# A change to a kernel

A Trainium2 kernel in raw Bass. Each change is traced through the code before it is run; then its result is given, and at the end why.

## The inputs

The reference program's inputs, by name, type and shape:

~~~text
L0_attn_hidden_states: float32 [4, 1024, 128]
L0_attn_w_q: float32 [1024, 128]
L0_attn_w_k: float32 [256, 128]
L0_attn_w_v: float32 [256, 128]
L0_attn_w_o: float32 [128, 1024]
L0_attn_w_kgen: float32 [3, 128]
L0_attn_b_kgen: float32 [3]
L0_attn_w_conv: float32 [128, 1, 3]
L0_attn_b_conv: float32 [128]
L0_ffn_Wr: float32 [128, 8]
L0_ffn_br: float32 [8]
L0_ffn_W1: float32 [8, 128, 512]
L0_ffn_b1: float32 [8, 512]
L0_ffn_W2: float32 [8, 512, 128]
L0_ffn_b2: float32 [8, 128]
L1_attn_Wqkv: float32 [1536, 128]
L1_attn_Wo: float32 [128, 512]
L1_ffn_router_w: float32 [128, 16]
L1_ffn_router_b: float32 [16]
L1_ffn_w1: float32 [16, 128, 256]
L1_ffn_b1: float32 [16, 256]
L1_ffn_w2: float32 [16, 256, 128]
L1_ffn_b2: float32 [16, 128]
~~~

## The kernel

This version passes the check below. Parts that the changes do not touch are left out, as marked.

~~~python
from contextlib import ExitStack
import numpy as np
import concourse.bass as bass
from concourse import mybir
F32, BF16, F16, U32 = (mybir.dt.float32, mybir.dt.bfloat16, mybir.dt.float16, mybir.dt.uint32)
ALU = mybir.AluOpType
ACT = mybir.ActivationFunctionType
AX = mybir.AxisListType.X
P = 128
BANK = 512
START = 1
PLACES = 2
EPS = 1e-5
def gated_layers(nc, x_in, w_q, w_k, w_v, w_o, w_kgen, b_kgen, w_conv, b_conv,
                 wr0, br0, w1_0, b1_0, w2_0, b2_0, w_qkv, w_o1, wr1, br1, w1_1, b1_1, w2_1, b2_1,
                 pos_t, out):
    B, S, C = x_in.shape
    D = 64
    NH = w_q.shape[0] // D
    NKV = w_k.shape[0] // D
    REP = NH // NKV
    T = S // P
    NT = B * T
    HALF = T // 2
    NCH = S // D
# ... lines 26 to 30 left out
    SCALE = float(D) ** -0.5
    MASKED = -1e30
    F16_MAX = 65504.0
    names = [("q", w_q), ("k", w_k), ("v", w_v), ("o", w_o), ("qkv", w_qkv), ("o1", w_o1)]
    col, n = {}, 0
    for name, w in names:
        col[name] = n
        n += w.shape[0] * w.shape[1] // C
    WCOLS = n
    ctx = ExitStack()
    with ctx:
        def sb(name, shape, dt=F32):
            return ctx.enter_context(nc.sbuf_tensor(name, shape, dt))
        def sem(name):
            return ctx.enter_context(nc.semaphore(name))
        ps = ctx.enter_context(nc.psum_tensor("ps", [P, 8, BANK], F32))
        x_sb = sb("x_sb", [P, NT, C])
        xnt = sb("xnt", [P, B, S + 2])
        big1 = sb("big1", [P, 2, 8, BANK])
        big2 = sb("big2", [P, T, NH * D])
        wt = sb("wt", [P, WCOLS])
        hcur = sb("hcur", [P, S])
        hcur_odd = sb("hcur_odd", [P, S])
        big3 = sb("big3", [P, 8, BANK])
        kst = sb("kst", [P, NKV, S], F16)
        kst2 = sb("kst2", [P, NKV, S], F16)
        vbd = sb("vbd", [P, NKV, T, OC])
        qhi = [sb(f"qhi{i}", [P, S], F16) for i in range(2)]
        q2 = [sb(f"q2{i}", [P, S], F16) for i in range(2)]
        wq_dup = [sb(f"wq_dup{i}", [P, P]) for i in range(2)]
        wk_dup = sb("wk_dup", [P, NKV, P])
        spare = big3[:].rearrange("p a b -> p (a b)")
        weighted_sb = [spare[:, i * S:(i + 1) * S].rearrange("p (a b) -> p a b", b=D) for i in range(2)]
        ident = sb("ident", [P, P])
# ... lines 65 to 73 stand in the diff
        att_t = [sb(f"att_t{i}", [P, 8, P]) for i in range(2)]
        prod = [sb(f"prod{i}", [P, C]) for i in range(2)]
        stat = sb("stat", [P, 4, NT])
# ... lines 77 to 106 left out
        def named(*names):
            return [sem(name) for name in names]
# ... lines 109 to 114 left out
        dve_step, centered, squared, var_ready, std_ready, normed, xt_psum, xt_copied = named(
            "dve_step", "centered", "squared", "var_ready", "std_ready", "normed", "xt_psum", "xt_copied")
        ctx_ready, dyn_psum, sig_ready, gate_psum, route_psum, route_ready = named(
# ... lines 118 to 127 stand in the diff
            "pv_psum", "o_ready", "y_psum", "prod_ready", "x_ready")
        logits_psum, shifted, r_exp, share_ready, st_psum1, e_ready1 = named(
# ... lines 130 to 145 left out
        flat2 = big2[:].rearrange("p a b -> p (a b)")
# ... lines 147 to 176 left out
        PART_TILES = (0, 1, 2, HALF)
        UNITS = [[(0, blk) for blk in range(HALF)], [(1, blk) for blk in range(T)]]
# ... lines 179 to 185 stand in the diff
        w2e = experts[:, 1].rearrange("p b (n c) -> p b n c", c=C)
        b2e = att_t[0][0:1, 0:B, :]
# ... lines 188 to 221 stand in the diff
            eng.wait_ge(signal, tally[0])
        def each_head1(eng, b, do):
            with eng.Fori(0, NH1 // 2 - 1) as g:
                for p in range(2):
                    do(b * NH1 + g * 2 + p, g * 2 + p, p, 3)
            for p in range(2):
                do(b * NH1 + NH1 - 2 + p, NH1 - 2 + p, p, 1 - p)
# ... lines 229 to 236 left out
        def _(sp):
# ... lines 238 to 240 left out
            for name, w in names:
                dst = wraw[:, col[name]:col[name] + w.shape[0] * w.shape[1] // C]
# ... lines 243 to 252 left out
            sp.dma_start(wr0_sb[:], wr0).then_inc(small_loaded, 16)
            sp.dma_start(br0_sb[:], br0.rearrange("(a e) -> a e", a=1)).then_inc(small_loaded, 16)
            sp.dma_start(wr1_sb[:], wr1).then_inc(pos_loaded, 16)
            sp.dma_start(br1_sb[:], br1.rearrange("(a e) -> a e", a=1).to_broadcast([P, E1])).then_inc(pos_loaded, 16)
            sp.dma_start(b2_sb[:], b2_1).then_inc(pos_loaded, 16)
# ... lines 258 to 260 left out
            sp.wait_ge(var_ready, B)
            sp.wait_ge(route_ready, 1)
            for b in range(B):
                e = sp.value_load(route_idx[0:1, b, 0:1], min_val=0, max_val=E0 - 1)
                sp.dma_start(w1e[:, b, :], w1_0[e]).then_inc(expert_loaded[b], 16)
                sp.dma_start(w2e[:, b], w2_0[e].rearrange("(n p) c -> p n c", p=P)).then_inc(expert_loaded[b], 16)
# ... lines 267 to 273 stand in the diff
            sp.dma_start(up_w, w1_1.rearrange("e c f -> c e f")).then_inc(experts_loaded, 16)
            for f in range(F1 // P):
                sp.dma_start(down_w[:, :, f, :], w2_1[:, f * P:(f + 1) * P, :].rearrange("e p c -> p e c")).then_inc(experts_loaded, 16)
            for b in range(B):
                sp.wait_ge(x1_ready, (b + 1) * T)
                sp.dma_start(out[b].rearrange("(t p) c -> p t c", p=P),
                             x_sb[:, b * T:(b + 1) * T, :]).then_inc(stored, 16)
            sp.wait_ge(stored, 16 * B)
        @block.gpsimd
        def _(pool):
# ... lines 284 to 301 left out
            for kv in range(NKV):
                wk = wt[:, col["k"] + kv * D:col["k"] + (kv + 1) * D]
                nc.gpsimd.tensor_copy(wk_dup[:, kv, 0:D], wk)
                last = nc.gpsimd.tensor_copy(wk_dup[:, kv, D:P], wk)
            last.then_inc(wk_ready, 1)
            def permute(b):
                pool.wait_ge(conv_ready, b + 1)
                if b:
                    pool.wait_ge(v_psum, b * NKV)
                nc.gpsimd.tensor_copy(hperm.rearrange("p (u c r) -> p c u r", u=U, c=NCH),
                                      hcurs[b % 2][:].rearrange("p (c u r) -> p c u r", u=U, c=NCH)).then_inc(perm_ready, 1)
# ... lines 313 to 344 stand in the diff
            nc.gpsimd.memset(carry[:, :, 0:1], 0.0).then_inc(masks_ready, 1)
            pool.wait_ge(acc_ready, PLACES * 4 + NT // 4 * E1 * 4)
            chain(pool_step, nc.gpsimd.memset(kst2[D:P, 0:2, :], 0.0), pool, step)
            chain(pool_step, nc.gpsimd.memset(kst2[MROWS, 0:2, :], 1.0), pool, step)
# ... lines 349 to 366 left out
        def _(act):
# ... lines 368 to 389 left out
            def gated(b):
                def hidden(u):
# ... lines 392 to 396 left out
                    act.wait_ge(f1_psum, b * U + u + 1)
                    nc.scalar.activation(hmids[b % 2][:, f, half * BANK:(half + 1) * BANK], ps[:, 4 + u % 2, :], ACT.Relu,
                                         bias=b1e[:, b, f:f + 1]).then_inc(f1_ready, 1)
                def gate_tile(t):
                    act.wait_ge(f2_psum, (b - 1) * T + t + 1)
                    nc.scalar.activation(g_all[:, (b - 1) * T + t, :], ps[:, 2 + t % 2, 0:C], ACT.Silu).then_inc(g_ready, 1)
                for i in range(U):
                    if b < B:
                        hidden(i)
                    if b > 0:
# ... lines 407 to 481 stand in the diff
                act.wait_ge(xt_copied, B * W1B + (b + 1) * W1B)
                nc.scalar.copy(x_hi[:, b * S:(b + 1) * S], xnt[:, b, 1:S + 1]).then_inc(x_hi_ready, 1)
# ... lines 484 to 486 left out
            nc.scalar.copy(up_hi, up_w).then_inc(w_hi_ready, 1)
            nc.scalar.copy(down_hi, down_w).then_inc(w_hi_ready, 1)
            for u in range(NT // 4):
# ... lines 490 to 492 left out
                nc.scalar.copy(att_t[u % 2][0:E1, 0:4, :].rearrange("p a b -> p (a b)"), ps[0:E1, u % 2, :]).then_inc(ct_ready, 1)
# ... lines 494 to 509 left out
            with act.Fori(0, B) as b:
# ... lines 511 to 513 left out
                def leading(H, p, i):
                    which, half = PARTS[i]
                    cols = slice(half * BANK, (half + 1) * BANK)
# ... lines 517 to 522 left out
                def max_rows1(H, p, half):
                    act.wait_ge(mt1_psum, START + H * 2 + half + 1)
                    for t in range(HALF):
                        c0 = half * BANK + t * P
                        last = nc.scalar.copy(q2[p][MROWS, c0:c0 + P], mt_ps[32 * t:32 * t + 32, :])
                    last.then_inc(mt1_ready, 1)
                def exps1(H, units, tiles_done=None):
                    for half, blk in units:
# ... lines 531 to 534 left out
                        c0 = unit_cols(half, blk)
# ... lines 536 to 560 left out
        def _(dve):
# ... lines 562 to 568 left out
            def do(ins):
                chain(dve_step, ins, dve, step)
            dve.wait_ge(ident_ready, 1)
            do(nc.vector.tensor_copy(ident_h[:], ident[:]))
            do(nc.vector.tensor_reduce(row_chunk[:], ident[:].rearrange("p (s c) -> p c s", c=16), AX, ALU.add))
            nc.vector.tensor_copy(ident_f16[:], ident[:])
            for i in range(2):
                nc.vector.tensor_reduce(chunk_rows[:, i * 16:(i + 1) * 16], ident[:].rearrange("p (c r) -> p c r", c=16), AX,
                                        ALU.add)
# ... lines 578 to 586 stand in the diff
            def norm_dve(L):
                bs = lambda b: slice(b * T, (b + 1) * T)
                for b in range(B):
                    if L == 0:
                        dve.wait_ge(x_loaded[b], 16)
                    do(nc.vector.tensor_reduce(stat[:, 0, bs(b)], x_sb[:, bs(b), :], AX, ALU.add))
                    do(nc.vector.tensor_scalar(stat[:, 1, bs(b)], stat[:, 0, bs(b)], 1.0 / C, None, ALU.mult))
                    nc.vector.tensor_tensor(xn[:, bs(b), :], x_sb[:, bs(b), :], wide(stat[:, 1, bs(b)], C),
                                            ALU.subtract).then_inc(centered, 1)
# ... lines 596 to 624 left out
            def convolve(b, k):
                wg, hc = lambda k: conv_wg[:, b, k:k + 1], hcurs[b % 2]
                if k == 0:
                    if b >= 2:
                        dve.wait_ge(perm_ready, b - 1)
                        dve.wait_ge(q_psum, (b - 1) * NH)
                    nc.vector.tensor_scalar(hc[:], xnt[:, b, 1:S + 1], wg(1), wg(3), ALU.mult,
                                            ALU.add).then_inc(conv_step, 1)
                else:
                    dve.wait_ge(conv_step, b * 2 + k)
                    first = 0 if k == 1 else 2
                    nc.vector.scalar_tensor_tensor(out=hc[:], in0=xnt[:, b, first:first + S], scalar=wg(first),
# ... lines 637 to 713 stand in the diff
                dve.wait_ge(x_hi_ready, b + 1)
                nc.vector.tensor_tensor(x_lo[:, b * S:(b + 1) * S], xnt[:, b, 1:S + 1], x_hi[:, b * S:(b + 1) * S],
                                        ALU.subtract).then_inc(x_lo_ready, 1)
# ... lines 717 to 723 left out
            nc.vector.tensor_tensor(rt[0], rt[0], wide(row, E1), ALU.subtract).then_inc(shifted, 1)
# ... lines 725 to 758 left out
            def chunk(k, more):
                for e in range(E1):
# ... lines 761 to 763 left out
                    for t in range(4):
# ... lines 765 to 767 left out
                        dst = whole if e == E1 - 1 else acc[:, t, :]
# ... lines 769 to 778 left out
            with dve.Fori(0, B) as b:
                nc.vector.tensor_copy(hcur[:], xnt[:, b, 1:S + 1]).then_inc(h1_ready, 1)
                def add_positions(H, i):
                    which, half = PARTS[i]
                    cols = slice(half * BANK, (half + 1) * BANK)
# ... lines 784 to 787 left out
                def rest(H, p, i):
                    which, half = PARTS[i]
                    cols = slice(half * BANK, (half + 1) * BANK)
# ... lines 791 to 849 left out
        def _(pe):
# ... lines 851 to 884 left out
            def gated(b):
# ... lines 886 to 894 left out
                def gate_tile(t):
                    n, hm = (b - 1) * T + t, hmids[(b - 1) % 2]
                    if t == 0:
                        pe.wait_ge(f1_ready, b * U)
# ... lines 899 to 903 left out
                    nc.tensor.matmul(ps[:, 2 + t % 2, 0:C], ones_row[:], b2e[:, b - 1, :], start=False,
                                     stop=True).then_inc(f2_psum, 1)
                for i in range(U):
                    if b < B:
                        hidden(i)
                    if b > 0:
# ... lines 910 to 965 stand in the diff
                    pe.wait_ge(q_ready, h + 1)
# ... lines 967 to 1066 stand in the diff
            tile = lambda n: xnt[:, n // T, 1 + n % T * P:1 + (n % T + 1) * P]
            for n in range(NT):
                last = nc.tensor.matmul(ps[:, 6, n * E1:(n + 1) * E1], tile(n), wr1_sb[:], start=True, stop=True)
# ... lines 1070 to 1091 left out
            def up(k, e, wait=True):
                for f in range(F1 // P):
                    if wait:
                        pe.wait_ge(up_ready, (k * E1 + e) * 2 + f - 3)
                    dst = ps[:, 2 * (e % 2) + f, :]
# ... lines 1097 to 1101 left out
            def down(k, e):
# ... lines 1103 to 1105 left out
                for t in range(4):
                    dst = ps[:, 4 + e % 2, t * C:(t + 1) * C]
# ... lines 1108 to 1128 left out
            with pe.Fori(0, B) as b:
                pe.wait_ge(h1_ready, b + 1)
                for t in range(T):
                    if t >= 2:
                        pe.wait_ge(v1_ready, b * T + t - 1)
                    wv = wt[:, col["qkv"]:col["qkv"] + NH1 * 3 * D].rearrange("p (h d) -> p h d", h=NH1)
# ... lines 1135 to 1159 left out
                def turned_scores1(H, p, units, first=False):
                    for half, blk in units:
                        u = H * NU + unit_index(half, blk)
                        c0 = unit_cols(half, blk)
# ... lines 1164 to 1266 left out
~~~

## The check

Each version is built for the chip and then run in the instruction-level simulator with its race detector on. The run must end, and the outputs must be finite and agree with the reference within bounds. A version can fail by a data race, a semaphore race, a deadlock, NaN or inf, wrong values, a read of memory that it has not written, or a refusal by the build. The simulator fills memory that was never written with NaN and refuses most reads of bytes that still belong to an earlier tile.

## Change 1, to the kernel above

~~~diff
--- before.py
+++ after.py
@@ -65,9 +65,8 @@
         ident_h = sb("ident_h", [P, P], BF16)
         row_chunk = sb("row_chunk", [P, 16])
         ident_f16 = sb("ident_f16", [P, P], F16)
-        negm = [sb(f"negm_{i}", [P, HALF, 16]) for i in range(2)]
-        mhls = [sb(f"mhl{i}", [P, HALF, 32], F16) for i in range(2)]
-        mhl = mhls[0]
+        negm = [sb(f"negm_{i}", [P, HALF, 32]) for i in range(2)]
+        mhl = sb("mhl", [P, HALF, 32], F16)
         chunk_rows = sb("chunk_rows", [P, 32])
         row_chunks = sb("row_chunks", [P, 4, P])
         zinv = sb("zinv", [P, P])
@@ -118,10 +117,10 @@
             "ctx_ready", "dyn_psum", "sig_ready", "gate_psum", "route_psum", "route_ready")
         conv_ready, conv_step = named("conv_ready", "conv_step")
         f1_psum, f1_ready, f2_psum, g_ready = named("f1_psum", "f1_ready", "f2_psum", "g_ready")
-        wk_ready, perm_ready, k_psum, k_hi, k_ready, v_psum, v_ready, q_psum, q_hi, q_ready = named(
-            "wk_ready", "perm_ready", "k_psum", "k_hi", "k_ready", "v_psum", "v_ready", "q_psum", "q_hi", "q_ready")
-        s_psum, s_max, mhi_ready, m_ready, mt_psum, mt_ready = named(
-            "s_psum", "s_max", "mhi_ready", "m_ready", "mt_psum", "mt_ready")
+        wk_ready, perm_ready, k_psum, k_hi, k_ready, v_psum, v_ready, q_psum, q_copied, q_hi, q_ready = named(
+            "wk_ready", "perm_ready", "k_psum", "k_hi", "k_ready", "v_psum", "v_ready", "q_psum", "q_copied", "q_hi",
+            "q_ready")
+        s_psum, s_max, mt_psum, mt_ready = named("s_psum", "s_max", "mt_psum", "mt_ready")
         st_psum, e_ready, sum_step, sum_ready, z_psum, zinv_ready, zb_psum, p_ready = named(
             "st_psum", "e_ready", "sum_step", "sum_ready", "z_psum", "zinv_ready", "zb_psum", "p_ready")
         pv_psum, o_ready, y_psum, prod_ready, x_ready = named(
@@ -179,7 +178,10 @@
         xn = big1[:].rearrange("p a b c -> p (a b c)")[:, 0:NT * C].rearrange("p (t c) -> p t c", c=C)
         sq = big1[:].rearrange("p a b c -> p (a b c)")[:, NT * C:2 * NT * C].rearrange("p (t c) -> p t c", c=C)
         wraw = big2[:].rearrange("p a b -> p (a b)")[:, 0:WCOLS]
-        outs = flat2.rearrange("p (f q) -> p f q", f=NH // 2)
+        fourth_region = flat2[:, 0:T * BANK].rearrange("p (u q) -> p u q", q=BANK)
+        V = flat2[:, T * BANK:T * BANK + NKV * T * D].rearrange("p (g u d) -> p g u d", g=NKV, d=D)
+        outs = flat2[:, 12 * BANK:14 * BANK].rearrange("p (a q) -> p a q", a=2)
+        q_whole = flat2[:, 14 * BANK:16 * BANK].rearrange("p (a q) -> p a q", a=2)
         hmids = [w.rearrange("p (f t) -> p f t", f=F0 // P) for w in (spare, flat2[:, 0:F0 // P * S])]
         experts = flat1[:, NT * C:NT * C + 2 * B * F0].rearrange("p (w b f) -> p w b f", w=2, b=B)
         w1e = experts[:, 0]
@@ -188,34 +190,38 @@
         g_all = vbd[:].rearrange("p k t c -> p (k t c)")[:, 0:NT * C].rearrange("p (t c) -> p t c", c=C)
         hcurs = [hcur, hcur_odd]
         hperm = pos2
-        V = kst[:, 2:4, :].rearrange("p a b -> p (a b)").bitcast(F32).rearrange("p (a u d) -> p a u d", a=2, d=D)
-        q_whole = kst2[:, 2:4, :].rearrange("p a b -> p (a b)").bitcast(F32).rearrange("p (a q) -> p a q", a=2)
-        sums = [w[:].rearrange("p (a f) c -> p a (f c)", a=2) for w in att_t]
+        sums = [w[:].rearrange("p f c -> p (f c)")[:, 0:BANK] for w in att_t]
         SLOTS = B * NH * 2
         U = S // P
         MROWS = slice(D, D + 32)
         mt_ps = ps[:, 7, :].bitcast(F16)[:, 0:P]
+        turned = ps[:, 7, 0:P]
+        z_ps = ps[:, 7, P:2 * P]
         s_ps = ps[:, 0:2, :].rearrange("p a b -> p (a b)")
         W1B = S // BANK
         def wide(ap, n):
             shape = list(ap.shape) + [n]
             return ap.unsqueeze(len(ap.shape)).to_broadcast(shape)
         def head_of(h):
-            pair = h // 4 % (NH // 2)
-            return h // (2 * NH), 2 * pair + h % 2, pair // (REP // 2), h // 2 % 2
-        def group_of(h):
-            return h // (4 * REP // 2)
+            pair = h // 2 % (NH // 2)
+            return h // (4 * NH // 2), 2 * pair + h % 2, pair // (REP // 2), h // NH % 2
         def weights_of(h):
-            return big1[:, 1] if h % 2 else (big1[:, 0], big3[:])[h // 2 % 2]
+            return (big1[:, 0], big1[:, 1], big3[:], fourth_region)[h % 4]
         def q_place(h):
             return h % 4 // 2, slice(h % 2 * BANK, (h % 2 + 1) * BANK)
-        def key_part(h):
-            return h % 8 - 4 if h % 8 in (4, 5) and 0 <= h // 8 + 1 < B * NKV else None
-        def takes_values(h):
-            return h % 8 == 6 and 0 <= h // 8 + 1 < B * NKV
-        def output_tiles(h):
-            b, o = h // (2 * NH) - 1, h % (2 * NH)
-            return (b, 2 * o) if o < HALF and 0 <= b < B else None
+        SHARED = {1: ("key", 2, 1), 3: ("value", 1, 0), 5: ("key", 3, 0), 7: ("key", 3, 1), 9: ("value", 2, 0),
+                  11: ("value", 3, 0), 21: ("key", 0, 0), 23: ("key", 0, 1), 25: ("key", 1, 0), 27: ("key", 1, 1),
+                  29: ("value", 0, 0), 31: ("key", 2, 0)}
+        def shared_of(h):
+            if h % (2 * NH) not in SHARED:
+                return None
+            what, g, i = SHARED[h % (2 * NH)]
+            b = h // (2 * NH) + (1 if h % (2 * NH) > NH else 0)
+            return (what, b, g, i) if 0 <= b < B else None
+        def pair_asked(h):
+            return h // 2 + 2 if h % 2 == 0 and 0 <= h // 2 + 2 < SLOTS // 2 else None
+        def pair_left(h):
+            return h // 2 - 2 if 0 <= h // 2 - 2 < SLOTS // 2 else None
         def chain(signal, ins, eng, tally):
             tally[0] += 1
             ins.then_inc(signal, 1)
@@ -267,7 +273,7 @@
                 sp.dma_start(b1e[:, b, :], b1_0[e].rearrange("(n p) -> p n", p=P),
                              allow_slow_non_contiguous=True).then_inc(expert_loaded[b], 16)
                 sp.dma_start(b2e[:, b, :], b2_0[e].rearrange("(a c) -> a c", a=1)).then_inc(expert_loaded[b], 16)
-            sp.wait_ge(x_ready, B * T)
+            sp.wait_ge(x_ready, B * 2)
             sp.dma_start(pos2[0:D, :], pos_t).then_inc(pos_loaded, 16)
             sp.dma_start(pos2[D:P, :], pos_t).then_inc(pos_loaded, 16)
             sp.wait_ge(xt_psum, 2 * B * W1B)
@@ -313,32 +319,29 @@
             def q_rest(h):
                 i, cols = q_place(h)
                 pool.wait_ge(q_hi, h + 1)
+                if h >= 4:
+                    pool.wait_ge(st_psum, (h - 3) * U)
                 nc.gpsimd.tensor_tensor(q2[i][0:D, cols], q_whole[0:D, h % 2], qhi[i][0:D, cols],
                                         ALU.subtract).then_inc(q_ready, 1)
-            def sum_units(h):
+            def sum_units(h, units):
                 e, w = weights_of(h), sums[h % 2]
-                if h >= 2:
-                    pool.wait_ge(z_psum, h - 1)
-                pool.wait_ge(e_ready, h * U + 4)
-                nc.gpsimd.tensor_tensor(w, e[:, 0:2], e[:, 2:4], ALU.add).then_inc(sum_step, 1)
-                pool.wait_ge(e_ready, h * U + 6)
-                pool.wait_ge(sum_step, h * 4 + 1)
-                nc.gpsimd.tensor_tensor(w, w, e[:, 4:6], ALU.add).then_inc(sum_step, 1)
-                pool.wait_ge(sum_step, h * 4 + 2)
-                nc.gpsimd.tensor_tensor(w[:, 0], w[:, 0], w[:, 1], ALU.add).then_inc(sum_step, 1)
-                pool.wait_ge(e_ready, h * U + 7)
-                pool.wait_ge(sum_step, h * 4 + 3)
-                nc.gpsimd.tensor_tensor(w[:, 0], w[:, 0], e[:, 6], ALU.add).then_inc(sum_step, 1)
-                pool.wait_ge(e_ready, h * U + 8)
-                pool.wait_ge(sum_step, h * 4 + 4)
-                nc.gpsimd.tensor_tensor(w[:, 0], w[:, 0], e[:, 7], ALU.add).then_inc(sum_ready, 1)
+                for u in units:
+                    if u == 1 and h >= 2:
+                        pool.wait_ge(z_psum, h - 1)
+                    pool.wait_ge(e_ready, h * U + u + 1)
+                    if u > 1:
+                        pool.wait_ge(sum_step, h * (U - 2) + u - 1)
+                    last = nc.gpsimd.tensor_tensor(w, e[:, 0] if u == 1 else w, e[:, u], ALU.add)
+                    last.then_inc(sum_step if u < U - 1 else sum_ready, 1)
             permute(0)
             for h in range(-4, SLOTS):
-                if 0 <= h + 2 < SLOTS:
-                    q_rest(h + 2)
                 if h >= 0:
-                    sum_units(h)
-                if h > 0 and h % (2 * NH) == 2 * NH - 5 and h < SLOTS - 8:
+                    sum_units(h, range(1, 3))
+                if 0 <= h + 3 < SLOTS:
+                    q_rest(h + 3)
+                if h >= 0:
+                    sum_units(h, range(3, U))
+                if h % (2 * NH) == NH + 2 and h // (2 * NH) + 1 < B and h > 0:
                     permute(h // (2 * NH) + 1)
             pool.wait_ge(pv_psum, SLOTS // 2 * U)
             chain(pool_step, nc.gpsimd.memset(carry[:], 1.0), pool, step)
@@ -407,75 +410,76 @@
                         gate_tile(i)
             for b in range(B + 1):
                 gated(b)
+            def whole_queries(k):
+                act.wait_ge(q_psum, k + 1)
+                if k:
+                    act.wait_ge(q_ready, 2 * k)
+                    act.wait_ge(q_hi, 2 * k)
+                nc.scalar.mul(q_whole[0:D, 0], ps[0:D, 7, :], SCALE)
+                nc.scalar.mul(q_whole[0:D, 1], ps[D:P, 7, :], SCALE).then_inc(q_copied, 1)
             def q_leading(h):
                 i, cols = q_place(h)
-                rows = slice(h % 2 * D, (h % 2 + 1) * D)
-                act.wait_ge(q_psum, h // 2 + 1)
-                if h >= 2:
-                    act.wait_ge(q_ready, h - 1)
+                act.wait_ge(q_copied, h // 2 + 1)
                 if h >= 4:
+                    act.wait_ge(q_ready, h - 3)
                     act.wait_ge(st_psum, (h - 3) * U)
-                nc.scalar.mul(q_whole[0:D, h % 2], ps[rows, 6, :], SCALE)
-                nc.scalar.mul(qhi[i][0:D, cols], ps[rows, 6, :], SCALE)
-                nc.scalar.mul(qhi[i][D:P, cols], ps[rows, 6, :], SCALE).then_inc(q_hi, 1)
+                nc.scalar.copy(qhi[i][0:D, cols], q_whole[0:D, h % 2])
+                nc.scalar.copy(qhi[i][D:P, cols], q_whole[0:D, h % 2]).then_inc(q_hi, 1)
             def max_rows(h):
                 i, cols = q_place(h)
                 act.wait_ge(mt_psum, h + 1)
+                if h >= 4:
+                    act.wait_ge(st_psum, (h - 3) * U)
                 for t in range(HALF):
                     c0 = cols.start + t * P
-                    last = nc.scalar.copy(q2[i][MROWS, c0:c0 + P], mt_ps[32 * t:32 * t + 32, :])
+                    last = nc.scalar.mul(q2[i][MROWS, c0:c0 + P], turned[32 * t:32 * t + 32, :], 0.5)
                 last.then_inc(mt_ready, 1)
             def exps(h, units):
                 for u in units:
                     act.wait_ge(st_psum, h * U + u + 1)
-                    if h % 2 and h >= 3:
-                        act.wait_ge(pv_psum, (h // 2 - 1) * U + u + 1)
-                    if not h % 2 and h >= 4:
+                    if h >= 4:
                         act.wait_ge(pv_psum, (h // 2 - 2) * U + u + 1)
                     nc.scalar.activation(weights_of(h)[:, u, :], ps[:, 2 + u % 2, :], ACT.Exp).then_inc(e_ready, 1)
-            def copy_keys(h):
-                G, i = group_of(h) + 1, key_part(h)
-                cols = slice(i * BANK, (i + 1) * BANK)
-                act.wait_ge(k_psum, G * W1B + i + 1)
-                if i == 0 and G >= 2:
-                    act.wait_ge(st_psum, (G - 1) * 8 * U)
-                nc.scalar.copy(kst[:, G % 2, cols], ps[:, 7, :])
-                nc.scalar.copy(kst2[0:D, G % 2, cols], ps[0:D, 7, :]).then_inc(k_hi, 1)
-            def copy_values(h):
-                G = group_of(h) + 1
-                act.wait_ge(v_psum, G + 1)
-                if G >= 2:
-                    act.wait_ge(pv_psum, (G - 1) * 4 * U)
-                nc.scalar.copy(V[:, G % 2].rearrange("p u d -> p (u d)"), ps[:, 7, :]).then_inc(v_ready, 1)
+            def copy_shared(h):
+                what, b, g, i = shared_of(h)
+                if what == "key":
+                    cols = slice(i * BANK, (i + 1) * BANK)
+                    act.wait_ge(k_psum, (b * NKV + g) * W1B + i + 1)
+                    if b:
+                        act.wait_ge(st_psum, ((b - 1) * 2 * NH + NH + 4 * g + 4) * U)
+                    nc.scalar.copy(kst[:, g, cols], ps[:, 7, :])
+                    nc.scalar.copy(kst2[0:D, g, cols], ps[0:D, 7, :]).then_inc(k_hi, 1)
+                else:
+                    act.wait_ge(v_psum, b * NKV + g + 1)
+                    if b:
+                        act.wait_ge(pv_psum, ((b - 1) * NH + NH // 2 + 2 * g + 2) * U)
+                    nc.scalar.copy(V[:, g].rearrange("p u d -> p (u d)"), ps[:, 7, :]).then_inc(v_ready, 1)
             def output(k):
-                b, head, g, s_half = head_of(2 * k)
                 act.wait_ge(pv_psum, (k + 1) * U)
-                if b and k % NH == 0:
-                    act.wait_ge(y_psum, b * T - HALF)
-                if b and k % NH == 1:
-                    act.wait_ge(y_psum, b * T)
-                nc.scalar.mul(outs[:, head // 2, s_half * BANK:(s_half + 1) * BANK], ps[:, 4, :],
-                              1.0 / (NCH + 1e-9)).then_inc(o_ready, 1)
-            for h in range(-4, SLOTS + 2):
+                if k >= 2:
+                    act.wait_ge(y_psum, k - 1)
+                nc.scalar.mul(outs[:, k % 2], ps[:, 4, :], 1.0 / (NCH + 1e-9)).then_inc(o_ready, 1)
+            for h in range(-11, SLOTS + 4):
+                here = 0 <= h < SLOTS
+                if here:
+                    exps(h, range(0, 1))
                 if 0 <= h + 1 < SLOTS:
                     max_rows(h + 1)
-                if 0 <= h < SLOTS:
-                    exps(h, range(0, 3))
-                if key_part(h) is not None:
-                    copy_keys(h)
-                if takes_values(h):
-                    copy_values(h)
-                if 0 <= h < SLOTS:
-                    exps(h, range(3, 5))
-                if h % 2 and h >= 3:
-                    output((h - 3) // 2)
-                if 0 <= h < SLOTS:
-                    exps(h, range(5, 7))
-                if 0 <= h + 3 < SLOTS and h % 2:
+                if here:
+                    exps(h, range(1, 2))
+                if 0 <= h + 3 < SLOTS:
                     q_leading(h + 3)
-                if 0 <= h + 3 < SLOTS and not h % 2:
-                    q_leading(h + 3)
-                if 0 <= h < SLOTS:
+                if here:
+                    exps(h, range(2, 6))
+                if h % 2 == 0 and pair_left(h) is not None:
+                    output(pair_left(h))
+                if here:
+                    exps(h, range(6, 7))
+                if pair_asked(h) is not None:
+                    whole_queries(pair_asked(h))
+                if shared_of(h) is not None:
+                    copy_shared(h)
+                if here:
                     exps(h, range(7, 8))
             norm_act(1)
             for b in range(B):
@@ -578,9 +582,12 @@
             for j in range(4):
                 last = nc.vector.tensor_copy(row_chunks[:, j, :].rearrange("p (c r) -> p c r", c=16),
                                              wide(ident[:, 32 * j:32 * j + 16], P // 16))
+            for i in range(2):
+                last = nc.vector.memset(negm[i][:], 0.0)
             last.then_inc(chunks_ready, 1)
+            do(nc.vector.tensor_scalar(row_chunk[:], row_chunk[:], 2.0, None, ALU.mult))
             dve.wait_ge(zeros_ready, 1)
-            for kv in range(2):
+            for kv in range(NKV):
                 last = nc.vector.tensor_copy(kst2[MROWS, kv, :].rearrange("p (u c r) -> p u c r", u=U, c=NCH),
                                              wide(row_chunk[MROWS, :].unsqueeze(1).to_broadcast([32, U, NCH]), P // NCH))
             last.then_inc(spread_ready, 1)
@@ -637,77 +644,66 @@
                                                    in1=hc[:], op0=ALU.mult,
                                                    op1=ALU.add).then_inc(conv_step if k == 1 else conv_ready, 1)
             def keys_rest(h):
-                G, i = group_of(h) + 1, key_part(h)
+                what, b, g, i = shared_of(h)
+                if what != "key":
+                    return
                 cols = slice(i * BANK, (i + 1) * BANK)
-                dve.wait_ge(k_hi, G * W1B + i + 1)
-                nc.vector.tensor_tensor(kst[D:P, G % 2, cols], ps[D:P, 7, :], kst[D:P, G % 2, cols],
+                dve.wait_ge(k_hi, (b * NKV + g) * W1B + i + 1)
+                nc.vector.tensor_tensor(kst[D:P, g, cols], ps[D:P, 7, :], kst[D:P, g, cols],
                                         ALU.subtract).then_inc(k_ready, 1)
             def maxima(h, t):
                 dve.wait_ge(s_psum, h * HALF + t + 1)
                 if t == 0 and h >= 2:
-                    dve.wait_ge(m_ready, h - 1)
-                nc.vector.tensor_reduce(negm[h % 2][:, t, :], s_ps.rearrange("p (u c r) -> p c u r", u=U, c=NCH),
+                    dve.wait_ge(mt_psum, h - 1)
+                nc.vector.tensor_reduce(negm[h % 2][:, t, 0:16], s_ps.rearrange("p (u c r) -> p c u r", u=U, c=NCH),
                                         mybir.AxisListType.XY, ALU.max, negate=True).then_inc(s_max, 1)
-            def split_maxima(h):
-                hl = mhls[h % 2]
-                dve.wait_ge(s_max, (h + 1) * HALF)
-                if h >= 2:
-                    dve.wait_ge(mt_psum, h - 1)
-                nc.vector.tensor_scalar(hl[:, :, 0:16], negm[h % 2][:], F16_MAX, -F16_MAX, ALU.min,
-                                        ALU.max).then_inc(mhi_ready, 1)
-                dve.wait_ge(mhi_ready, h + 1)
-                nc.vector.tensor_tensor(hl[:, :, 16:32], negm[h % 2][:], hl[:, :, 0:16], ALU.subtract).then_inc(m_ready, 1)
             def invert(h):
                 dve.wait_ge(z_psum, h + 1)
                 if h:
                     dve.wait_ge(zb_psum, h)
-                nc.vector.reciprocal(zinv[:], ps[:, 5, 0:P]).then_inc(zinv_ready, 1)
+                nc.vector.reciprocal(zinv[:], z_ps).then_inc(zinv_ready, 1)
             def normalize(h, i):
                 e = weights_of(h)[:, 2 * i:2 * i + 2, :]
-                if i == 0:
-                    dve.wait_ge(zb_psum, h + 1)
+                dve.wait_ge(zb_psum, h + 1)
                 nc.vector.tensor_tensor(e, e, ps[:, 5, :].unsqueeze(1).to_broadcast([P, 2, BANK]),
                                         ALU.mult).then_inc(p_ready, 1)
-            def add_gated(h):
-                b, first = output_tiles(h)
-                for t in range(first, first + 2):
-                    n = b * T + t
-                    dve.wait_ge(y_psum, b * T + first + 2)
-                    nc.vector.tensor_tensor(prod[t % 2][:], ps[:, 7, t % 2 * C:(t % 2 + 1) * C], g_all[:, n, :],
-                                            ALU.mult).then_inc(prod_ready, 1)
-                    dve.wait_ge(prod_ready, n + 1)
-                    nc.vector.tensor_tensor(x_sb[:, n, :], x_sb[:, n, :], prod[t % 2][:], ALU.add).then_inc(x_ready, 1)
+            def add_gated(n):
+                tiles = slice(n * HALF, (n + 1) * HALF)
+                dve.wait_ge(y_psum, (n + 1) * NH // 2)
+                nc.vector.tensor_tensor(g_all[:, tiles, :], ps[:, 6, :].rearrange("p (t c) -> p t c", c=C),
+                                        g_all[:, tiles, :], ALU.mult).then_inc(prod_ready, 1)
+                dve.wait_ge(prod_ready, n + 1)
+                nc.vector.tensor_tensor(x_sb[:, tiles, :], x_sb[:, tiles, :], g_all[:, tiles, :], ALU.add).then_inc(x_ready, 1)
             for k in range(3):
                 convolve(0, k)
             dve.wait_ge(g_ready, NT)
-            for h in range(-4, SLOTS + 4):
-                more, late = 0 <= h + 2 < SLOTS, 0 <= h - 1 < SLOTS
+            for h in range(-11, SLOTS + 6):
+                more, late, later = 0 <= h + 2 < SLOTS, 0 <= h - 1 < SLOTS, 0 <= h - 2 < SLOTS
                 if more:
                     maxima(h + 2, 0)
+                if later:
+                    normalize(h - 2, 2)
+                if more:
+                    maxima(h + 2, 1)
                 if late:
                     invert(h - 1)
+                if later:
+                    normalize(h - 2, 3)
                 if more:
-                    maxima(h + 2, 1)
-                if key_part(h) is not None:
-                    keys_rest(h)
-                if output_tiles(h) is not None:
-                    add_gated(h)
+                    maxima(h + 2, 2)
+                if h % 2 and pair_left(h) is not None and pair_left(h) % (NH // 2) == NH // 2 - 1:
+                    add_gated(pair_left(h) // (NH // 2))
+                if 0 < h < SLOTS - 2 * NH and h % (2 * NH) in range(NH - 3, NH):
+                    convolve(h // (2 * NH) + 1, h % (2 * NH) - NH + 3)
                 if late:
                     normalize(h - 1, 0)
-                    normalize(h - 1, 1)
-                if more:
-                    maxima(h + 2, 2)
-                if late:
-                    normalize(h - 1, 2)
                 if more:
                     maxima(h + 2, 3)
+                if shared_of(h) is not None:
+                    keys_rest(h)
                 if late:
-                    normalize(h - 1, 3)
-                if more:
-                    split_maxima(h + 2)
-                if 0 < h < SLOTS - 8 and h % (2 * NH) in range(2 * NH - 8, 2 * NH - 5):
-                    convolve(h // (2 * NH) + 1, h % (2 * NH) - 2 * NH + 8)
-            dve.wait_ge(x_ready, B * T)
+                    normalize(h - 1, 1)
+            dve.wait_ge(x_ready, B * 2)
             norm_dve(1)
             do(nc.vector.memset(mhl[:], 0.0))
             for b in range(B):
@@ -910,56 +906,69 @@
                         gate_tile(i)
             for b in range(B + 1):
                 gated(b)
-            def project_keys(h):
-                G, i = group_of(h) + 1, key_part(h)
-                if i == 0:
-                    pe.wait_ge(perm_ready, G // NKV + 1)
+            def bank_free(h):
+                for s in (h - 1, h - 2):
+                    if pair_asked(s) is not None:
+                        pe.wait_ge(q_copied, pair_asked(s) + 1)
+                        break
+                for s in (h - 1, h - 2, h - 3, h - 4):
+                    if shared_of(s) is not None:
+                        what, b, g, i = shared_of(s)
+                        if what == "key":
+                            pe.wait_ge(k_ready, (b * NKV + g) * W1B + i + 1)
+                        else:
+                            pe.wait_ge(v_ready, b * NKV + g + 1)
+                        break
+            def bank_turned(h):
+                if 0 <= h + 1 < SLOTS:
+                    pe.wait_ge(mt_ready, h + 2)
+                if 0 <= h - 1 < SLOTS:
+                    pe.wait_ge(zinv_ready, h)
+            def project_shared(h):
+                what, b, g, i = shared_of(h)
+                bank_free(h)
+                bank_turned(h)
+                pe.wait_ge(perm_ready, b + 1)
+                if what == "key":
+                    nc.tensor.matmul(ps[:, 7, :], wk_dup[:, g, :], hperm[:, i * BANK:(i + 1) * BANK], start=True,
+                                     stop=True).then_inc(k_psum, 1)
                 else:
-                    pe.wait_ge(k_ready, G * W1B + 1)
-                nc.tensor.matmul(ps[:, 7, :], wk_dup[:, G % NKV, :], hperm[:, i * BANK:(i + 1) * BANK], start=True,
-                                 stop=True).then_inc(k_psum, 1)
-            def project_values(h):
-                G = group_of(h) + 1
-                wv = wt[:, col["v"] + G % NKV * D:col["v"] + (G % NKV + 1) * D]
-                for u in range(U):
-                    last = nc.tensor.matmul(ps[:, 7, u * D:(u + 1) * D], hperm[:, u * P:(u + 1) * P], wv, start=True,
-                                            stop=True)
-                last.then_inc(v_psum, 1)
-            def queries(k):
-                b, head, g, s_half = head_of(2 * k)
+                    wv = wt[:, col["v"] + g * D:col["v"] + (g + 1) * D]
+                    for u in range(U):
+                        last = nc.tensor.matmul(ps[:, 7, u * D:(u + 1) * D], hperm[:, u * P:(u + 1) * P], wv, start=True,
+                                                stop=True)
+                    last.then_inc(v_psum, 1)
+            def queries(h):
+                k = pair_asked(h)
+                b, head, g, half = head_of(2 * k)
+                bank_free(h)
+                bank_turned(h)
                 pe.wait_ge(conv_ready, b + 1)
-                if k:
-                    pe.wait_ge(q_hi, 2 * k)
-                nc.tensor.matmul(ps[:, 6, :], wt[:, col["q"] + head * D:col["q"] + (head + 2) * D],
-                                 hcurs[b % 2][:, s_half * BANK:(s_half + 1) * BANK], start=True,
+                nc.tensor.matmul(ps[:, 7, :], wt[:, col["q"] + head * D:col["q"] + (head + 2) * D],
+                                 hcurs[b % 2][:, half * BANK:(half + 1) * BANK], start=True,
                                  stop=True).then_inc(q_psum, 1)
             def scores(h, t):
-                G = group_of(h)
+                b, head, g, half = head_of(h)
                 i, cols = q_place(h)
                 if t == 0:
                     pe.wait_ge(q_hi, h + 1)
-                    pe.wait_ge(k_ready, (G + 1) * W1B)
+                    pe.wait_ge(k_ready, (b * NKV + g + 1) * W1B)
                 if h or t:
                     pe.wait_ge(s_max, h * HALF + t)
                 for c in range(W1B):
                     last = nc.tensor.matmul(ps[:, c, :], qhi[i][:, cols.start + t * P:cols.start + (t + 1) * P],
-                                            kst[:, G % 2, c * BANK:(c + 1) * BANK], start=True, stop=True)
+                                            kst[:, g, c * BANK:(c + 1) * BANK], start=True, stop=True)
                 last.then_inc(s_psum, 1)
             def turn_maxima(h):
-                pe.wait_ge(m_ready, h + 1)
+                pe.wait_ge(s_max, (h + 1) * HALF)
                 if h:
                     pe.wait_ge(mt_ready, h)
-                before = h - 2
-                if key_part(before) is not None:
-                    pe.wait_ge(k_ready, (group_of(before) + 1) * W1B + key_part(before) + 1)
-                if takes_values(before):
-                    pe.wait_ge(v_ready, group_of(before) + 2)
-                if output_tiles(before) is not None:
-                    b, first = output_tiles(before)
-                    pe.wait_ge(prod_ready, b * T + first + 2)
-                nc.tensor.transpose(mt_ps, mhls[h % 2][:].rearrange("p a b -> p (a b)"), ident_f16[:]).then_inc(mt_psum, 1)
+                if h >= 3:
+                    pe.wait_ge(zinv_ready, h - 2)
+                bank_free(h - 1)
+                nc.tensor.transpose(turned, negm[h % 2][:].rearrange("p a b -> p (a b)"), ident[:]).then_inc(mt_psum, 1)
             def turned_scores(h, u):
-                G = group_of(h)
+                g = head_of(h)[2]
                 i, cols = q_place(h)
                 if u == 0:
                     pe.wait_ge(mt_ready, h + 1)
@@ -967,100 +976,98 @@
                 if h * U + u >= 2:
                     pe.wait_ge(e_ready, h * U + u - 1)
                 dst = ps[:, 2 + u % 2, :]
-                nc.tensor.matmul(dst, kst[:, G % 2, u * P:(u + 1) * P], qhi[i][:, cols], start=True, stop=False)
-                nc.tensor.matmul(dst, kst2[:, G % 2, u * P:(u + 1) * P], q2[i][:, cols], start=False,
+                nc.tensor.matmul(dst, kst[:, g, u * P:(u + 1) * P], qhi[i][:, cols], start=True, stop=False)
+                nc.tensor.matmul(dst, kst2[:, g, u * P:(u + 1) * P], q2[i][:, cols], start=False,
                                  stop=True).then_inc(st_psum, 1)
             def sum_chunks(h):
                 pe.wait_ge(sum_ready, h + 1)
                 if h:
-                    pe.wait_ge(p_ready, h * 4)
+                    pe.wait_ge(zinv_ready, h)
+                bank_free(h + 1)
+                if h + 2 < SLOTS:
+                    pe.wait_ge(mt_ready, h + 3)
                 for j in range(4):
-                    last = nc.tensor.matmul(ps[32 * j:32 * j + 32, 5, 0:P], chunk_rows[:], sums[h % 2][:, 0, j * P:(j + 1) * P],
+                    last = nc.tensor.matmul(ps[32 * j:32 * j + 32, 7, P:2 * P], chunk_rows[:], sums[h % 2][:, j * P:(j + 1) * P],
                                             start=True, stop=True)
                 last.then_inc(z_psum, 1)
             def spread_inverse(h):
                 pe.wait_ge(zinv_ready, h + 1)
+                if h:
+                    pe.wait_ge(p_ready, h * 4)
                 for j in range(4):
                     last = nc.tensor.matmul(ps[:, 5, j * P:(j + 1) * P], row_chunks[:, j, :], zinv[:], start=True, stop=True)
                 last.then_inc(zb_psum, 1)
-            def products(k, units):
-                G = group_of(2 * k)
-                for u in units:
-                    if u == 0:
-                        pe.wait_ge(v_ready, G + 1)
-                        if k:
-                            pe.wait_ge(o_ready, k)
-                    if u % 2 == 0:
-                        pe.wait_ge(p_ready, (2 * k + 1) * 4 + u // 2 + 1)
-                    for m in range(2):
-                        last = nc.tensor.matmul(ps[m * D:(m + 1) * D, 4, :], V[:, G % 2, u, :],
-                                                weights_of(2 * k + m)[:, u, :], start=(u == 0), stop=(u == U - 1))
-                    last.then_inc(pv_psum, 1)
-            def project_output(h):
-                b, first = output_tiles(h)
-                pe.wait_ge(o_ready, (b + 1) * NH - (1 if first < HALF else 0))
-                pe.wait_ge(mt_ready, min(h + 2, SLOTS))
-                if first:
-                    pe.wait_ge(prod_ready, b * T + first)
-                for t in range(first, first + 2):
-                    for f in range(NH // 2):
-                        last = nc.tensor.matmul(ps[:, 7, t % 2 * C:(t % 2 + 1) * C], outs[:, f, t * P:(t + 1) * P],
-                                                wt[:, col["o"] + f * P:col["o"] + (f + 1) * P],
-                                                start=(f == 0), stop=(f == NH // 2 - 1))
-                    last.then_inc(y_psum, 1)
+            def products(k, u):
+                b, head, g, half = head_of(2 * k)
+                if u == 0:
+                    pe.wait_ge(v_ready, b * NKV + g + 1)
+                    if k:
+                        pe.wait_ge(o_ready, k)
+                pe.wait_ge(p_ready, (2 * k + 1) * 4 + u // 2 + 1)
+                for m in range(2):
+                    last = nc.tensor.matmul(ps[m * D:(m + 1) * D, 4, :], V[:, g, u, :], weights_of(2 * k + m)[:, u, :],
+                                            start=(u == 0), stop=(u == U - 1))
+                last.then_inc(pv_psum, 1)
+            def quarter(h, q):
+                k, u = (h // 2 - 2, 5 + q) if h % 2 == 0 and q < 3 else (h // 2 - 1, 0 if h % 2 == 0 else 1 + q)
+                if 0 <= k < SLOTS // 2:
+                    products(k, u)
+            def project_output(k):
+                f = k % (NH // 2)
+                pe.wait_ge(o_ready, k + 1)
+                if f == 0 and k:
+                    pe.wait_ge(prod_ready, k // (NH // 2))
+                for t in range(HALF):
+                    last = nc.tensor.matmul(ps[:, 6, t * C:(t + 1) * C], outs[:, k % 2, t * P:(t + 1) * P],
+                                            wt[:, col["o"] + f * P:col["o"] + (f + 1) * P],
+                                            start=(f == 0 and t == 0), stop=(f == NH // 2 - 1 and t == HALF - 1))
+                last.then_inc(y_psum, 1)
             pe.wait_ge(wk_ready, 1)
             pe.wait_ge(spread_ready, 1)
             pe.wait_ge(chunks_ready, 1)
             pe.wait_ge(zeros_ready, 1)
             pe.wait_ge(g_ready, NT)
-            for h in range(-4, SLOTS + 4):
+            for h in range(-11, SLOTS + 6):
                 here, more, late = 0 <= h < SLOTS, 0 <= h + 2 < SLOTS, 0 <= h - 1 < SLOTS
+                if here:
+                    turned_scores(h, 0)
                 if 0 <= h + 1 < SLOTS:
                     turn_maxima(h + 1)
+                quarter(h, 0)
+                if more:
+                    scores(h + 2, 1)
                 if here:
-                    turned_scores(h, 0)
                     turned_scores(h, 1)
-                if more:
-                    scores(h + 2, 0)
+                if h % 2 and pair_left(h) is not None:
+                    project_output(pair_left(h))
                 if here:
                     turned_scores(h, 2)
                 if late:
                     sum_chunks(h - 1)
-                if h % 2 and 3 <= h < SLOTS + 2:
-                    products((h - 3) // 2, range(4, U))
+                quarter(h, 1)
+                if more:
+                    scores(h + 2, 2)
                 if here:
                     turned_scores(h, 3)
+                    turned_scores(h, 4)
                 if late:
                     spread_inverse(h - 1)
                 if more:
-                    scores(h + 2, 1)
-                if here:
-                    turned_scores(h, 4)
-                if key_part(h) is not None or takes_values(h):
-                    if h >= 0:
-                        pe.wait_ge(mt_ready, h + 2)
-                    if key_part(h) is not None:
-                        project_keys(h)
-                    else:
-                        if h < 0:
-                            pe.wait_ge(k_ready, W1B)
-                        project_values(h)
-                if output_tiles(h) is not None:
-                    project_output(h)
+                    scores(h + 2, 3)
                 if here:
                     turned_scores(h, 5)
-                if more:
-                    scores(h + 2, 2)
-                if 0 <= h + 3 < SLOTS and h % 2:
-                    queries((h + 3) // 2)
+                quarter(h, 2)
                 if here:
                     turned_scores(h, 6)
-                if more:
-                    scores(h + 2, 3)
+                if pair_asked(h) is not None:
+                    queries(h)
+                if shared_of(h) is not None:
+                    project_shared(h)
+                if 0 <= h + 3 < SLOTS:
+                    scores(h + 3, 0)
                 if here:
                     turned_scores(h, 7)
-                if not h % 2 and 2 <= h < SLOTS + 2:
-                    products((h - 2) // 2, range(0, 4))
+                quarter(h, 3)
             norm_pe(1)
             pe.wait_ge(xt_copied, 2 * B * W1B)
             pe.wait_ge(pos_loaded, 16 * 7)
~~~

### Trace

1. The hunks in order.
- Buffers: `negm` goes from 16 to 32 columns. The `mhls` pair becomes one `mhl`.
- Semaphores: `q_copied` is new. `mhi_ready` and `m_ready` go.
- Aliases: `fourth_region`, `V`, `outs` and `q_whole` now lie in `flat2`. `sums` is 512 wide. `turned` and `z_ps` share bank 7.
- Indices: `head_of`, `weights_of` (four regions), `SHARED`, `pair_asked`, `pair_left`.
- SP: the `x_ready` count becomes B*2.
- Pool: `q_rest` gains a wait, `sum_units` is split, `permute` moves.
- ACT: `whole_queries`, `max_rows` with 0.5, `copy_shared`, `output`.
- DVE: `negm` memset, `row_chunk` doubled, spread over NKV, `add_gated` in place, new order.
- PE: `bank_free`, `bank_turned`, `queries` in bank 7, z in bank 7, y accumulated in bank 6, `quarter`.

2. Sizes. `HALF` tiles of C fill a bank, so C=128, T=U=8, S=1024. The old period of 8 slots per group gives REP=4, and `kst[:, 2:4]` gives NKV=4, so NH=16. `flat2` has 8192 floats. `fourth_region` is 0:4096, `V` 4096:6144, `outs` 6144:7168, `q_whole` 7168:8192. They are disjoint and fit exactly. SBUF grows by 512 B for `negm` and loses 256 B of `mhls`; the total cannot be formed.

3. Is `fourth_region` free of `hmids[1]`? Its first write is exps(3,0), after `st_psum`, which follows PE's gated matmuls in order. Closed.

4. Shared order. For b=0 the loop starts at h=-11, and -11%32=21, b=-1+1=0: keys (0,0), (0,1) at -9, (1,0), (1,1), value 0 at -3, key (2,0) at -1, (2,1) at 1, value 1 at 3, keys (3,·) at 5 and 7, values 2 and 3 at 9 and 11. The counts `(b*NKV+g)*W1B+i+1` rise in that order. Needs: scores(0,0) at h=-3 wants k_ready 2, done at -9. scores(8,0) at 5 wants 6, done at 1. scores(12,0) at 9 wants 8, done at 7. products(4,0) at h=10 wants v_ready 3, copied at 9. Overwrite: key (1,0,0) at h=21 waits for st_psum 160, slots 0 to 19, the last user of g=0. V[:,0] waits for pv_psum (8+2)*8. Closed.

5. Convolve and permute. convolve(1) runs at h=13..15, permute(1) at 18 with v_psum 4 reached at 11, and project_shared at 21 wants perm_ready 2. Query pair 16 is asked at h=28, with conv_ready 2 met. Closed.

6. Bank 7 collisions, the main suspicion. Take iteration h. turn_maxima(h+1) waits for mt_ready h+1 (ACT's earlier read), zinv_ready h-1 (DVE's read of z for h-2), and `bank_free(h)`, which covers queries or shared work of h-1 and h-2. ACT then reads `turned`. sum_chunks(h-1) waits for mt_ready h+2, so PE does not write z while ACT reads, and invert(h-1) begins after that read too. queries(h) waits for mt_ready h+2 and zinv_ready h. For keys, DVE's read waits for `k_hi`, and PE waits for `k_ready`. The PSUM page counts two readers in one bank and quadrant as a collision; these waits separate ACT and DVE as well. At h'=SLOTS-2 the skipped mt_ready wait has no turn left to guard: the last one was covered by sum_chunks(SLOTS-3). Closed.

7. Query staging. At h=-4, queries 0 gives q_copied 1; q_leading(0) and q_rest(0) run at -3; q_leading(1) and q_rest(1) at -2. whole_queries(1) then wants q_ready 2 and q_hi 2, both supplied. At a middle even h it wants q_ready h+4, made by q_rest(h+3), which sits behind sum_units needing e_ready 8h+3. ACT has already issued those exponents. No cycle.

8. PE against DVE. DVE at h does maxima(h+2,0), normalize(h-2,2), maxima 1, invert(h-1), normalize(h-2,3), maxima 2, normalize(h-1,0), maxima 3, keys, normalize(h-1,1). PE gives scores 1, z, scores 2, the inverse spread, scores 3. spread_inverse(h-1) wants p_ready 4(h-1), from normalize(h-2,3), right behind invert(h-1). `p_ready` rises in slot order. No cycle.

9. Products. k=0: u=0 at h=2, u=1..4 at h=3, u=5..7 at h=4. exps(4,5..7) wait for exactly these; quarter(4,2) comes before turned_scores(4,6). output(0) at h=4 sits after exps 5 and before exps 6, so PE reaches quarter 2 first. products(1,0) in quarter(4,3) wants o_ready 1. Last: k=63 ends at h=130, output(63) is at 130 in a range ending 131, and project_output(63) and its add are at 131, below 134. Closed.

10. Bank 6. `start=(f == 0 and t == 0)` clears the bank's bits; t=1..3 of f=0 overwrite on clear bits, and f=1..7 add, as the Trainium skill's PSUM page says. prod_ready n guards the next start. `outs` is reused after y_psum k-1. `g_all` tiles n*4..n*4+3 match `head_of`'s b and half. Closed.

11. Sums. Six `sum_step` increments per slot, waits 6h+u-1, `sum_ready` at u=7, and z_psum h-1 before the buffer is reused. Correct.

12. Maximum rows. Columns 16:32 of `negm` are zeroed before `chunks_ready`, which PE awaits, and the transpose is float32 to float32. Half the maximum in fp16 times 2.0 in `kst2` gives the rounded maximum; the rounding is the same in numerator and sum, so it cancels. The range stays near 131008. `row_chunk` is chained before its read. maxima(h',0) waits for mt_psum h'-1 before rewriting `negm`.

13. `kst2[96:128, 2:4]` is now a matmul operand. The write behind `zeros_ready` is in left-out lines, unchanged; whether it covers kv 2 and 3 is not shown. Whether layer 1 uses `negm` or `x_ready` is not shown either.

14. Weighing: no printed line fails. The riskiest new access is z in bank 7 beside `turned`, closed by `pe.wait_ge(mt_ready, h + 3)` and `pe.wait_ge(zinv_ready, h - 2)`. The residual risk is the unseen zero fill of `kst2`, which would show as an unwritten read or NaN. The forecast is a pass.

Verdict before the run: it passes the check (chance of passing: 79 in 100).

### Result

The version passed the check. It also gave the right result on a Trainium2 chip.

## Why change 1 passed

A near version failed with a data race:

~~~text
RaceCondition: Serialization hazard (Pool instruction with Q7 core 0 reading SBUF partitions 64-79 then Pool instruction with Q7 core 4 reading SBUF partitions 64-79): the earlier instruction is Pool instruction #29 and engine Pool is only synchronized with Pool instructions through #28 when the current instruction issues; two Q7 cores both reading, or both writing, the same 16 SBUF partitions at the same time can corrupt data and hang the Pool engine (seen on trn2 hardware). Make the Pool engine wait for the earlier instruction's completion before it issues the current one.
Earlier instruction:
[cut]
~~~

From that version to this one (the hunks that bear on the fault; 6 others are left out):

~~~diff
--- before.py
+++ after.py
@@ -319,9 +319,8 @@
             def q_rest(h):
                 i, cols = q_place(h)
-                rows = slice(h % 2 * D, (h % 2 + 1) * D)
                 pool.wait_ge(q_hi, h + 1)
                 if h >= 4:
                     pool.wait_ge(st_psum, (h - 3) * U)
-                nc.gpsimd.tensor_tensor(q2[i][0:D, cols], q_whole[rows, h // 2 % 2], qhi[i][rows, cols],
+                nc.gpsimd.tensor_tensor(q2[i][0:D, cols], q_whole[0:D, h % 2], qhi[i][0:D, cols],
                                         ALU.subtract).then_inc(q_ready, 1)
             def sum_units(h, units):
@@ -414,16 +413,17 @@
             def whole_queries(k):
                 act.wait_ge(q_psum, k + 1)
-                if k >= 2:
-                    act.wait_ge(q_ready, 2 * (k - 1))
-                nc.scalar.mul(q_whole[:, k % 2], ps[:, 7, :], SCALE).then_inc(q_copied, 1)
+                if k:
+                    act.wait_ge(q_ready, 2 * k)
+                    act.wait_ge(q_hi, 2 * k)
+                nc.scalar.mul(q_whole[0:D, 0], ps[0:D, 7, :], SCALE)
+                nc.scalar.mul(q_whole[0:D, 1], ps[D:P, 7, :], SCALE).then_inc(q_copied, 1)
             def q_leading(h):
                 i, cols = q_place(h)
-                rows = slice(h % 2 * D, (h % 2 + 1) * D)
                 act.wait_ge(q_copied, h // 2 + 1)
                 if h >= 4:
                     act.wait_ge(q_ready, h - 3)
                     act.wait_ge(st_psum, (h - 3) * U)
-                nc.scalar.copy(qhi[i][0:D, cols], q_whole[rows, h // 2 % 2])
-                nc.scalar.copy(qhi[i][D:P, cols], q_whole[rows, h // 2 % 2]).then_inc(q_hi, 1)
+                nc.scalar.copy(qhi[i][0:D, cols], q_whole[0:D, h % 2])
+                nc.scalar.copy(qhi[i][D:P, cols], q_whole[0:D, h % 2]).then_inc(q_hi, 1)
             def max_rows(h):
                 i, cols = q_place(h)
~~~

The easiest place to break is the Pool queue, where `q_rest(h + 3)` stands between two parts of `sum_units(h, ...)` with no wait on its completion. The next sum waits for `e_ready` and `sum_step`, and neither proves that `q_rest(3)` is done.

In the near version an odd slot read `q_whole[rows, h // 2 % 2]` and `qhi[i][rows, cols]` with `rows` 64 to 127. Cores are counted from the operand's start partition, so core 0 read partitions 64-79. A full-height Pool instruction starts at 0 and reads them with core 4. The message names exactly those two cores and partitions. The pair is likely `q_rest` of an odd slot followed by a `sum_units` add, since the message is cut.

This version reads `q_whole[0:D, h % 2]` and `qhi[i][0:D, cols]`, so in `q_rest` and the sums each partition keeps its core. ACT does the move: `nc.scalar.mul(q_whole[0:D, 1], ps[D:P, 7, :], SCALE)`. The price is a single staging pair, guarded by `act.wait_ge(q_ready, 2 * k)` and `act.wait_ge(q_hi, 2 * k)`.

The deciding rule comes from the message. The GPSIMD page adds that consecutive Pool instructions are no barrier between cores.

The trace in hindsight. The forecast was right. Steps 6 to 9 carried it, with the bank 7 waits and the queue orders. Step 7 checked the counts of the query staging but not which Q7 core reads which partitions, so the risk that broke the near version was never tested. Step 9's last trip, k=63 and h=130, assumes B=4. Step 3 tested only `fourth_region` against `hmids[1]`, not `V` or `q_whole`. Step 13 rested on left-out lines. The passing run settles its doubts about the zero fill of `kst2` and the layer 1 uses, and it clears the unformed SBUF total of step 2.

To carry over. When a Pool instruction on partitions 64 to 127 sits beside full-height Pool instructions, count the Q7 cores from each operand's start partition and look for a completion wait between them; semaphores of other engines' work may not supply it.
